# A change to a kernel

A Trainium2 kernel in raw Bass. Each change is traced through the code before it is run; then its result is given, and at the end why.

## The inputs

The reference program's inputs, by name, type and shape:

~~~text
dense_ctx: float32 [1024, 16]
ids: int32 [1024, 24]
tbl_0: float32 [1000, 16]
tbl_1: float32 [125000, 16]
tbl_2: float32 [125000, 16]
tbl_3: float32 [1250, 16]
tbl_4: float32 [1000, 16]
tbl_5: float32 [12500, 16]
tbl_6: float32 [1250, 16]
tbl_7: float32 [12500, 16]
tbl_8: float32 [1000, 16]
tbl_9: float32 [1250, 16]
tbl_10: float32 [1000, 16]
tbl_11: float32 [1250, 16]
tbl_12: float32 [12500, 16]
tbl_13: float32 [1250, 16]
tbl_14: float32 [1000, 16]
tbl_15: float32 [1250, 16]
tbl_16: float32 [1250, 16]
tbl_17: float32 [12500, 16]
tbl_18: float32 [1000, 16]
tbl_19: float32 [125000, 16]
tbl_20: float32 [125000, 16]
tbl_21: float32 [125000, 16]
tbl_22: float32 [1250, 16]
tbl_23: float32 [125000, 16]
W_top1: float32 [208, 512]
b_top1: float32 [512]
W_top2: float32 [512, 256]
b_top2: float32 [256]
W_top3: float32 [256, 1]
L0_rec_W0: float32 [576, 64]
L0_rec_W1: float32 [1536, 64]
L0_rec_W2: float32 [1536, 64]
~~~

## The kernel

This version passes the check below. Lines that stand in the diff are not repeated here, as marked.

~~~python
from contextlib import ExitStack
import numpy as np
import concourse.bass as bass
from concourse import mybir
F32 = mybir.dt.float32
BF16 = mybir.dt.bfloat16
I32 = mybir.dt.int32
ALU = mybir.AluOpType
ACT = mybir.ActivationFunctionType
AX_X = mybir.AxisListType.X
P = 128
B, F, D = 1024, 24, 16
H = 64
TILES = B // P
COLS = D * P
BLK = 512
HALF = 2 * BLK
PARTS = 3
FP = PARTS * F
N1 = 512
N2 = 256
JS = F // 2 + 1
J_CHUNK = P // F
# ... lines 24 to 69 stand in the diff
MLP_OUTS = [(layer, g, m) for layer, g in ((0, 0), (0, 1), (1, 0), (0, 2), (1, 1), (2, 0), (1, 2), (2, 1), (2, 2))
            for m in range(MLP_M[layer])]
GK = 4
GROUPS = P // 8
NC = L2_CHUNKS + 1
def build_tower(nc, ids, tables, w0a, w0b, w1, w2, wt1a, wt1b, bt1, wt2, bt2, wt3, dense_t, sel_in,
                mask_in, ident_in, out):
    with ExitStack() as ctx:
        def sb(name, shape, dt=F32):
            return ctx.enter_context(nc.sbuf_tensor(name, shape, dt))
        def sem(name):
            return ctx.enter_context(nc.semaphore(name))
        sel = sb("sel", [FP, SEL_COLS], BF16)
        mask = sb("mask", [P, 8])
        ident = sb("ident", [P, P])
        ident_b = sb("ident_b", [P, P], BF16)
        w0_a = sb("w0_a", [COMMON_ROWS, L1_CHUNKS, H])
        w0_b = sb("w0_b", [COMMON_ROWS, L1_CHUNKS, H])
        w0 = sb("w0", [COMMON_ROWS, L1_CHUNKS, H])
        w1_sb = sb("w1_sb", [P, L2_CHUNKS, H])
        w2_sb = sb("w2_sb", [P, L2_CHUNKS, H])
        wt1a_sb = sb("wt1a_sb", [P, N1])
        wt1b_sb = sb("wt1b_sb", [H + D, N1])
        wt2_sb = sb("wt2_sb", [P, N1 // P, N2])
        wt3_sb = sb("wt3_sb", [P, N2 // P])
        bt1_sb = sb("bt1_sb", [P, N1 // P])
        bt2_sb = sb("bt2_sb", [P, N2 // P])
        ids_sb = sb("ids_sb", [P, TILES, F], I32)
        emb = [sb(f"emb{s}", [P, F * D]) for s in range(2)]
        rest = sb("rest", [P, F * D])
# ... lines 100 to 107 stand in the diff
        x0diag = sb("x0diag", [P, GROUPS, 2, 8, NC])
        gram = sb("gram", [P, NC, P])
        z23 = sb("z23", [P, B])
        z1 = sb("z1", [P, 2 * TILES, BLK // D])
        zin_b = sb("zin_b", [H + D, B])
# ... lines 113 to 124 stand in the diff
        misc = ctx.enter_context(nc.psum_tensor("misc", [P, BLK], F32))
        xt_bank = [bank[0:FP, :].bitcast(BF16) for bank in (misc, acc1)]
        const_in = sem("const_in")
        mlp_in = sem("mlp_in")
        ids_in = sem("ids_in")
        const_done = sem("const_done")
        gathered = [sem(f"gathered{s}") for s in range(2)]
        split_step = sem("split_step")
        misc_ready = sem("misc_ready")
# ... lines 134 to 141 stand in the diff
        z1_done = sem("z1_done")
        x2_done = sem("x2_done")
        z1_copied = sem("z1_copied")
        mlp_ready = sem("mlp_ready")
        mlp_done = sem("mlp_done")
        stored = sem("stored")
        def item(i, n):
            return PRO + PER_STEP * i + n
        def plan(i):
            return MIDDLE if not isinstance(i, int) else FIRST if i == 0 else FINAL if i == TILES - 1 else MIDDLE
# ... lines 152 to 158 stand in the diff
            return list(plan(i).side.values()).index(("xt", 1))
        def has_next(i):
            return not (isinstance(i, int) and i == TILES - 1)
        def has_last(i):
            return not (isinstance(i, int) and i == 0)
        def x1_bank(tile, h):
            return misc if isinstance(tile, int) and tile == 0 and h == 1 else acc1
        def after(eng, s, value):
            if not (isinstance(value, int) and value <= 0):
                eng.wait_ge(s, value)
        def cols(h, half):
            return slice((2 * h + half) * BLK, (2 * h + half + 1) * BLK)
        def group_cols(t, k):
            return t[:, k * P:(k + 1) * P]
        def steps(eng, body):
            body(0, 0)
            with eng.Fori(0, (TILES - 2) // 2) as turn:
# ... lines 176 to 188 stand in the diff
            eng.wait_ge(split_step, 4 * t + 2)
            eng.tensor_copy(parts[:, :, F:2 * F], r).then_inc(split_step, 1)
            eng.wait_ge(split_step, 4 * t + 3)
            eng.tensor_tensor(parts[:, :, 2 * F:3 * F], r, parts[:, :, F:2 * F], ALU.subtract)\
                .then_inc(split_step, 1)
        block = ctx.enter_context(nc.Block())
        @block.sync
        def _(sp):
            sp.dma_start(ids_sb[:, :, :], ids.rearrange("(t p) f -> p t f", p=P)).then_inc(ids_in, 16)
            for dst, src in ((sel, sel_in), (ident, ident_in), (mask, mask_in), (w0_a, w0a), (w0_b, w0b),
                             (w1_sb, w1), (w2_sb, w2)):
                sp.dma_start(dst[:], src).then_inc(const_in, 16)
# ... lines 201 to 221 stand in the diff
        @block.gpsimd
        def _(pool):
            def gather(t):
                e3 = emb[t % 2][:, :].rearrange("p (f d) -> p f d", f=F)
                if t >= 2:
                    pool.wait_ge(split_step, 4 * (t - 1))
                for f in range(F):
                    pool.indirect_dma_start(
                        out=e3[:, f, :], out_offset=None, in_=tables[f],
# ... lines 231 to 240 stand in the diff
            dve.tensor_tensor(w0[:, :, :], w0_a[:, :, :], w0_b[:, :, :], ALU.add).then_inc(const_done, 1)
            for k in range(GROUPS):
                last = dve.tensor_copy(x0diag[:, k, :, :, L2_CHUNKS],
# ... lines 244 to 252 stand in the diff
            def sum_x1(tile, h):
# ... lines 254 to 262 stand in the diff
                product(n, what, spread[n % 2], 0, n % PAIR_BUFS)
# ... lines 264 to 289 stand in the diff
            def copy(dst, src):
                return act.activation(dst, src, ACT.Copy)
            def take(number, what, slot, i):
                kind, r = what
                act.wait_ge(misc_ready, number + 1)
                if kind == "xt":
                    copy(x0parts[1 - slot][:, :].rearrange("p (k d r) -> p d k r", d=D, r=8)[:, r * 8:(r + 1) * 8],
                         xt_bank[r].rearrange("p (d k r) -> p d k r", d=8, r=8)).then_inc(misc_free, 1)
                elif kind == "x0t":
                    x0 = misc[:, 0:GROUPS * F].rearrange("p (k e c) -> p k e c", k=GROUPS, e=2)
                    for b in range(8):
                        last = act.activation(x0diag[:, :, :, b, 0:L2_CHUNKS], x0, ACT.Copy, scale=mask[:, b:b + 1])
                    last.then_inc(misc_free, 1)
                elif kind == "x2t":
                    copy(x2t[:, r * 8:(r + 1) * 8, :].rearrange("p (e k) h -> p k e h", e=2),
                         misc[:, :].rearrange("p (k e h) -> p k e h", k=4, e=2)).then_inc(misc_free, 1)
                elif kind == "z3":
                    at = (i - 1) * P
                    act.wait_ge(misc_free, number)
                    copy(z23[0:H, bass.ds(at, P)], gram[0:H, L2_CHUNKS, :])
                    for b in range(2):
                        last = copy(z23[H:P, bass.ds(at + b * (P // 2), P // 2)], misc[b * H:(b + 1) * H, 0:P // 2])
                    last.then_inc(misc_free, 1)
# ... lines 313 to 332 stand in the diff
            act.wait_ge(const_in, 16 * 7)
            copy(ident_b[:, :], ident[:, :]).then_inc(const_done, 1)
# ... lines 335 to 348 stand in the diff
                        take(rounds(i) + rnd, side[n], slot, i)
                        rnd += 1
                    if has_next(i):
# ... lines 352 to 369 stand in the diff
                    take(base + o, TAIL_ROUNDS[o], 0, TILES)
                at, n = MLP_COLS[g]
                act.wait_ge(mlp_ready, o + 1)
                if layer == 2:
                    for b in range(2):
                        last = copy(y[:, at + b * n // 2:at + (b + 1) * n // 2], bank(o)[b * H:b * H + 1, 0:n // 2])
                    last.then_inc(mlp_done, 1)
                else:
                    hidden, bias = ((h1, bt1_sb), (h2_rows, bt2_sb))[layer]
                    act.activation(hidden(m)[:, at:at + n], bank(o)[:, 0:n], ACT.Relu,
                                   bias=bias[:, m:m + 1]).then_inc(mlp_done, 1)
        @block.tensor
        def _(pe):
            def spread_x0(first, rows, src, h, ring):
                for half in range(2):
                    last = pe.matmul(spread[ring][0:rows, half * BLK:(half + 1) * BLK], sel[:, first:first + rows],
# ... lines 386 to 407 stand in the diff
                    pe.wait_ge(z1_done, 2 * i + 2)
                else:
                    after(pe, misc_free, number)
                if what[0] == "x2t":
                    pe.wait_ge(x2_done, 2 * i)
            def side_round(what, slot, i):
                kind, r = what
                if kind == "xt":
                    pe.wait_ge(split_step, 4 * (i + 1) + 4)
                    for d in range(8):
                        last = pe.transpose(xt_bank[r][:, d * P:(d + 1) * P], parts[:, r * 8 + d, :], ident_b[:, :])
                elif kind == "x0t":
                    for k in range(GROUPS):
                        last = pe.matmul(misc[:, k * F:(k + 1) * F], group_cols(x0parts[slot][:, :], k),
                                         sel[:, SEL_FIELDS:SEL_FIELDS + F], start=True, stop=True)
                elif kind == "x2t":
                    for k in range(4):
                        last = pe.transpose(misc[:, k * P:(k + 1) * P], group_cols(x2[:, r, :], k), ident[:, :])
                elif kind == "z3":
                    for c in range(L2_CHUNKS):
                        for b in range(2):
                            last = pe.matmul(misc[b * H:(b + 1) * H, 0:P // 2], w2_sb[:, c, :],
                                             gram[:, c, b * (P // 2):(b + 1) * (P // 2)],
                                             start=(c == 0), stop=(c == L2_CHUNKS - 1))
                else:
                    for k in range(GK):
                        for e in range(2):
                            last = pe.matmul(misc[e * H:(e + 1) * H, k * 8 * NC:(k + 1) * 8 * NC],
                                             x2t[:, r * GK + k, :], x0diag[:, r * GK + k, e, :, :],
                                             start=True, stop=True)
                last.then_inc(misc_ready, 1)
            pe.wait_ge(const_done, 3)
            side_round(("xt", 0), 1, -1)
            side_round(("xt", 1), 1, -1)
# ... lines 442 to 457 stand in the diff
                rnd = 0
                uses = plan(i).spreads
                for n, what in enumerate(items):
                    late = n in side and side[n][0] == "x2t"
                    if n in side:
                        if not has_last(i) and rnd == 0:
                            pe.wait_ge(z1_done, 2)
# ... lines 465 to 493 stand in the diff
            steps(pe, body)
            count = len(L2_ITEMS)
            for n in range(count - LAG, count):
                contract(item(TILES - 1, n), L2_ITEMS[n], TILES - 1, n % PAIR_BUFS)
            base = rounds(TILES - 1) + len(SIDE_LAST)
            pe.wait_ge(mlp_in, 16 * 7)
            pe.wait_ge(z1_copied, 2)
            for o, (layer, g, m) in enumerate(MLP_OUTS):
                if o < len(TAIL_ROUNDS):
                    side_waits(base + o, TAIL_ROUNDS[o], TILES)
                    side_round(TAIL_ROUNDS[o], 0, TILES)
                at, n = MLP_COLS[g]
                if layer == 0 and g == 2:
                    pe.wait_ge(misc_free, base + len(TAIL_ROUNDS))
                after(pe, mlp_done, o - 3)
                if layer > 0:
                    pe.wait_ge(mlp_done, MLP_OUTS.index((layer - 1, g, MLP_M[layer - 1] - 1)) + 1)
                if layer == 0:
                    pe.matmul(bank(o)[:, 0:n], wt1b_sb[:, m * P:(m + 1) * P], zin_b[:, at:at + n],
                              start=True, stop=False)
                    last = pe.matmul(bank(o)[:, 0:n], wt1a_sb[:, m * P:(m + 1) * P], z23[:, at:at + n],
                                     start=False, stop=True)
                elif layer == 1:
                    for k in range(N1 // P):
                        last = pe.matmul(bank(o)[:, 0:n], wt2_sb[:, k, m * P:(m + 1) * P], h1(k)[:, at:at + n],
                                         start=(k == 0), stop=(k == N1 // P - 1))
                else:
                    for k in range(N2 // P):
                        for b in range(2):
                            last = pe.matmul(bank(o)[b * H:b * H + 1, 0:n // 2], wt3_sb[:, k:k + 1],
                                             h2[:, k, at + b * n // 2:at + (b + 1) * n // 2],
                                             start=(k == 0), stop=(k == N2 // P - 1))
                last.then_inc(mlp_ready, 1)
def selectors():
    sel = np.zeros((PARTS, F, SEL_COLS), mybir.dt.np(BF16))
    for c in range(L1_CHUNKS):
        for m in range(L1_ROWS[c]):
# ... lines 531 to 536 stand in the diff
def layer1_rows(w):
    w = w.reshape(F, F, H)
    a = np.zeros((L1_CHUNKS, J_CHUNK, F, H), w.dtype)
    b = np.zeros((L1_CHUNKS, J_CHUNK, F, H), w.dtype)
    for j in range(JS):
        for f in range(F):
            g = (f + j) % F
            a[j // J_CHUNK, j % J_CHUNK, f] = w[f, g]
# ... lines 545 to 550 stand in the diff
    x = {k: np.asarray(v) for k, v in inputs.items()}
    w0a, w0b = layer1_rows(x["L0_rec_W0"])
    wt1 = x["W_top1"]
    group = np.arange(P)[:, None] % 8 == np.arange(8)[None, :]
    arrays = {
# ... lines 556 to 562 stand in the diff
        "bt1": x["b_top1"].reshape(N1 // P, P).T,
        "wt2": x["W_top2"].reshape(N1 // P, P, N2).transpose(1, 0, 2),
        "bt2": x["b_top2"].reshape(N2 // P, P).T,
        "wt3": x["W_top3"].reshape(N2 // P, P).T,
        "dense_t": x["dense_ctx"].T,
        "sel": selectors(),
        "mask": group.astype(np.float32),
        "ident": np.eye(P, dtype=np.float32),
    }
    for f in range(F):
        arrays[f"tbl_{f}"] = x[f"tbl_{f}"]
    arrays = {k: np.ascontiguousarray(v) for k, v in arrays.items()}
    nc = bacc.Bacc("TRN2", target_bir_lowering=False, num_devices=1)
    ap = {k: nc.dram_tensor(f"in_{k}", v.shape, mybir.dt.from_np(v.dtype), kind="ExternalInput").ap()
          for k, v in arrays.items()}
    out = nc.dram_tensor("out_y", (B, 1), F32, kind="ExternalOutput").ap()
    build_tower(nc, ap["ids"], [ap[f"tbl_{f}"] for f in range(F)], ap["w0a"], ap["w0b"], ap["w1"],
                ap["w2"], ap["wt1a"], ap["wt1b"], ap["bt1"], ap["wt2"], ap["bt2"], ap["wt3"], ap["dense_t"],
                ap["sel"], ap["mask"], ap["ident"], out)
    got = run_bass_kernel_spmd(nc, [{f"in_{k}": v for k, v in arrays.items()}], core_ids=[0])
    return got.results[0]["out_y"]
~~~

## The check

Each version is built for the chip and then run in the instruction-level simulator with its race detector on. The run must end, and the outputs must be finite and agree with the reference within bounds. A version can fail by a data race, a semaphore race, a deadlock, NaN or inf, wrong values, a read of memory that it has not written, or a refusal by the build. The simulator fills memory that was never written with NaN and refuses most reads of bytes that still belong to an earlier tile. The race detector takes semaphore waits and drains, with what follows from them, as order. Queue order serves between TensorE's matmuls and transposes, except in the row-tile case below; on another engine it does not order a compute instruction's write after an earlier compute instruction's read, whatever the distance. It also counts as data races, when nothing orders them, two engines on one PSUM bank and 32-partition quadrant, reads included; two matmuls from different row tiles of one tiling mode into one bank and quadrant; and two Pool instructions in which different Q7 cores both read or both write the same 16 partitions, the cores being counted from each operand's start partition. A wait on an engine's compute instruction covers its earlier compute instructions. Most reads of SBUF or PSUM bytes last written under another tensor's name are refused, padding included.

## Change 1, to the kernel above

~~~diff
--- before.py
+++ after.py
@@ -24,46 +24,56 @@
 L1_CHUNKS = -(-JS // J_CHUNK)
 L1_ROWS = [F * min(J_CHUNK, JS - J_CHUNK * c) for c in range(L1_CHUNKS)]
 COMMON_ROWS = J_CHUNK * F
-L2_CHUNKS = F // 2
+FIELD_GROUPS, FIELDS = 3, 8
+UNIT_GROUPS, UNITS = 4, 16
+L2_CHUNKS = FIELD_GROUPS * UNIT_GROUPS
 SEL_L1 = 0
 SEL_COMMON = SEL_L1 + L1_CHUNKS * COMMON_ROWS
-SEL_FIELDS = SEL_COMMON + COMMON_ROWS
+SEL_ROWS = SEL_COMMON + COMMON_ROWS
+SEL_FIELDS = SEL_ROWS + FIELD_GROUPS * P
 SEL_COLS = SEL_FIELDS + F
-L2_ITEMS = [("L2", c, h) for c in range(L2_CHUNKS) for h in range(2)]
-L1_ITEMS = [[("L1", c, h) for c in range(L1_CHUNKS)] for h in range(2)]
-L1_AT = [(10, 12, 13), (20, 22, 23)]
-def full_step():
-    places = {n: what for half, ns in zip(L1_ITEMS, L1_AT) for what, n in zip(half, ns)}
-    rest = iter(L2_ITEMS)
-    return [places[n] if n in places else next(rest) for n in range(len(L2_ITEMS) + len(places))]
-FULL = full_step()
-PER_STEP = len(FULL)
-FIRST_ITEMS = L1_ITEMS[0] + L1_ITEMS[1]
-PRO = len(FIRST_ITEMS)
+L2_ITEMS = [("L2", g, j, h) for h in range(2) for g in range(FIELD_GROUPS) for j in range(UNIT_GROUPS)]
+L1_ITEMS = [("L1", c, 0, h) for h in range(2) for c in range(L1_CHUNKS)]
+SETS = 2 * FIELD_GROUPS
 LAG = 3
 PAIR_BUFS = 6
-AHEAD = 1
-DMA_BUFS = 4
-assert L2_CHUNKS % DMA_BUFS == 0
-COMMON_AT = (6, 8)
-COMMON_AT_FIRST = (9, 10)
-SIDE = {3: ("xt", 0), 4: ("xt", 1), 6: ("x2t", 0), 9: ("x2t", 1), 11: ("gram", 0), 13: ("gram", 1),
-        15: ("gram", 2), 17: ("gram", 3), 19: ("x0t", 0), 23: ("z3", 0)}
-SIDE_FIRST = {6: ("xt", 0), 7: ("xt", 1), 23: ("x0t", 0)}
+PRO = len(L1_ITEMS)
+class Plan:
+    def __init__(self, l1_at=(), common_at=(), common_slot=(), side=(), split_at=None, place={}):
+        self.side, self.split_at, self.common_at = dict(side), split_at, common_at
+        rest = iter(L2_ITEMS)
+        places = dict(zip(l1_at, L1_ITEMS))
+        count = len(L2_ITEMS) + len(l1_at)
+        self.items = [places[n] if n in places else next(rest) for n in range(count)]
+        self.sets = [[n for n, w in enumerate(self.items) if w[0] == "L2" and (w[3], w[1]) == (k // 3, k % 3)]
+                     for k in range(SETS)]
+        self.l1_last = [max((n for n, w in enumerate(self.items) if w[0] == "L1" and w[3] == h), default=None)
+                        for h in range(2)]
+        uses = [(max(0, ns[0] - 1), k % 2, ("rows", k)) for k, ns in enumerate(self.sets)]
+        uses += [(at, slot, ("common", h)) for h, (at, slot) in enumerate(zip(common_at, common_slot))]
+        for n in l1_at:
+            live = sum(ns[0] <= n for ns in self.sets) - 1
+            uses.append((n - 1, (live + 1) % 2, ("item", n)))
+        self.spreads = sorted(uses, key=lambda use: use[0])
+        self.uses = [use for _, _, use in self.spreads]
+        self.slots = {use: slot for _, slot, use in self.spreads}
+        self.before = {}
+        last = {}
+        for use in self.uses:
+            self.before[use] = last.get(self.slots[use])
+            last[self.slots[use]] = use
+    def source(self, n):
+        return ("item", n) if self.items[n][0] == "L1" else ("rows", 3 * self.items[n][3] + self.items[n][1])
+SIDE = {3: ("xt", 0), 5: ("xt", 1), 7: ("x2t", 0), 9: ("x2t", 1), 11: ("gram", 0), 13: ("gram", 1),
+        15: ("gram", 2), 17: ("gram", 3), 19: ("x0t", 0), 24: ("z3", 0)}
+SIDE_FIRST = {7: ("xt", 0), 8: ("xt", 1), 23: ("x0t", 0)}
 SIDE_LAST = {n: s for n, s in SIDE.items() if s[0] != "xt"}
-class Plan:
-    def __init__(self, items, common_at, side):
-        self.items, self.common_at, self.side = items, common_at, side
-        uses = [(at, ("common", h)) for h, at in enumerate(common_at)]
-        uses += [(max(0, n - AHEAD), ("item", n)) for n, what in enumerate(items) if what[0] == "L1"]
-        self.spreads = sorted(uses)
-        self.uses = [use for _, use in self.spreads]
-        self.l1_last = [max((n for n, w in enumerate(items) if w[0] == "L1" and w[2] == h), default=None)
-                        for h in range(2)]
-MIDDLE = Plan(FULL, COMMON_AT, SIDE)
-FIRST = Plan(FULL, COMMON_AT_FIRST, SIDE_FIRST)
-FINAL = Plan(L2_ITEMS, (), SIDE_LAST)
-assert FIRST.uses[-2:] == MIDDLE.uses[-2:]
+MIDDLE = Plan((11, 14, 16, 21, 23, 27), (6, 9), (0, 1), SIDE, 0)
+FIRST = Plan((15, 18, 20, 24, 26, 27), (10, 13), (1, 0), SIDE_FIRST, 5)
+FINAL = Plan(side=SIDE_LAST)
+PER_STEP = len(MIDDLE.items)
+assert FIRST.items[-LAG:] == MIDDLE.items[-LAG:] and PER_STEP % PAIR_BUFS == 0 and PRO % PAIR_BUFS == 0
+SUM_AT = 4
 TAIL_ROUNDS = [("x2t", 0), ("x2t", 1)] + [("gram", r) for r in range(4)] + [("z3", 0)]
 MLP_COLS = [(0, BLK), (BLK, B - P - BLK), (B - P, P)]
 MLP_M = [N1 // P, N2 // P, 1]
@@ -100,8 +110,8 @@
         parts = sb("parts", [P, D, FP], BF16)
         x0parts = [sb(f"x0parts{s}", [FP, COLS], BF16) for s in range(2)]
         common = sb("common", [COMMON_ROWS, COLS])
-        x1 = [sb(f"x1_{s}", [P, COLS]) for s in range(2)]
-        spread_in = [sb(f"spread_in{s}", [P, COLS]) for s in range(DMA_BUFS)]
+        x1 = sb("x1", [P, 2, BLK])
+        units = [sb(f"units{s}", [P, UNIT_GROUPS, COLS]) for s in range(2)]
         pairs = [sb(f"pairs{s}", [P, HALF]) for s in range(PAIR_BUFS)]
         x2 = sb("x2", [P, 2, BLK])
         x2t = sb("x2t", [P, GROUPS, H])
@@ -113,12 +123,12 @@
         h2 = sb("h2", [P, N2 // P, B])
         y = sb("y", [1, B])
         def h1(m):
-            return x1[m // 2][:, (m % 2) * B:(m % 2 + 1) * B]
+            return units[0][:, m, 0:B]
         def h2_rows(m):
             return h2[:, m, :]
         def bank(n):
             return spread[n // 2 % 2][:, n % 2 * BLK:(n % 2 + 1) * BLK]
-        x0_dram = [nc.dram_tensor(f"x0_dram{s}", (F, COLS), F32).ap() for s in range(2)]
+        x1_dram = [nc.dram_tensor(f"x1_dram{h}", (H, HALF), F32).ap() for h in range(2)]
         spread = [ctx.enter_context(nc.psum_tensor(f"spread{s}", [P, HALF], F32)) for s in range(2)]
         acc2 = ctx.enter_context(nc.psum_tensor("acc2", [P, 2, BLK], F32))
         acc1 = ctx.enter_context(nc.psum_tensor("acc1", [P, BLK], F32))
@@ -134,8 +144,8 @@
         misc_free = sem("misc_free")
         spread_ready = sem("spread_ready")
         common_done = sem("common_done")
-        x0_stored = [sem(f"x0_stored{s}") for s in range(2)]
-        spread_landed = [sem(f"spread_landed{s}") for s in range(DMA_BUFS)]
+        x1_stored = sem("x1_stored")
+        units_in = [[[sem(f"units_in{s}_{h}_{j}") for j in range(UNIT_GROUPS)] for h in range(2)] for s in range(2)]
         pairs_done = sem("pairs_done")
         main_done = sem("main_done")
         x1_done = sem("x1_done")
@@ -152,7 +162,7 @@
         def spread_number(i, use):
             return (2 + PRO) + len(MIDDLE.uses) * i + plan(i).uses.index(use)
         def spread_slot(i, use):
-            return plan(i).uses.index(use) % 2
+            return plan(i).slots[use]
         def rounds(i):
             return 2 if isinstance(i, int) and i == 0 else 2 + len(SIDE_FIRST) + len(SIDE) * (i - 1)
         def last_transpose(i):
@@ -176,13 +186,11 @@
                 body(turn * 2 + 1, 1)
                 body(turn * 2 + 2, 0)
             body(TILES - 1, 1)
-        def split(eng, t):
-            src = emb[t % 2][:, :].rearrange("p (f d) -> p d f", f=F)
+        def split(eng, t, par):
+            src = emb[par][:, :].rearrange("p (f d) -> p d f", f=F)
             r = rest[:, :].rearrange("p (d f) -> p d f", f=F)
-            eng.wait_ge(gathered[t % 2], (t // 2 + 1) * 16 * F)
-            if t > 0:
-                before = 2 if t == 1 else rounds(t - 2) + last_transpose(t - 2) + 1
-                eng.wait_ge(misc_ready, before)
+            eng.wait_ge(gathered[par], (t - par) * (8 * F) + 16 * F)
+            after(eng, common_done, 2 * t)
             eng.tensor_copy(parts[:, :, 0:F], src).then_inc(split_step, 1)
             eng.wait_ge(split_step, 4 * t + 1)
             eng.tensor_tensor(r, src, parts[:, :, 0:F], ALU.subtract).then_inc(split_step, 1)
@@ -201,21 +209,22 @@
             for dst, src in ((wt1a_sb[:, :], wt1a), (wt1b_sb[:, :], wt1b), (wt2_sb[:, :, :], wt2), (wt3_sb[:, :], wt3),
                              (bt1_sb[:, :], bt1), (bt2_sb[:, :], bt2), (zin_b[H:H + D, :], dense_t)):
                 sp.dma_start(dst, src).then_inc(mlp_in, 16)
-            def body(i, slot):
-                items = plan(i).items
-                for c in range(L2_CHUNKS):
-                    if c >= DMA_BUFS:
-                        sp.wait_ge(pairs_done, item(i, items.index(("L2", c - DMA_BUFS, 1))) + 1)
-                    elif has_last(i):
-                        last_use = FULL.index(("L2", L2_CHUNKS + c - DMA_BUFS, 1)) - PER_STEP
-                        sp.wait_ge(pairs_done, item(i, last_use) + 1)
-                    if c == 0:
-                        sp.wait_ge(x0_stored[slot], (i - slot) * 8 + 16)
-                    for e in range(2):
-                        sp.dma_start(spread_in[c % DMA_BUFS][e * H:(e + 1) * H, :],
-                                     x0_dram[slot][2 * c + e:2 * c + e + 1, :].to_broadcast([H, COLS]))\
-                            .then_inc(spread_landed[c % DMA_BUFS], 16)
-            steps(sp, body)
+            def spread_units(t, slot, h):
+                sp.wait_ge(x1_done, 2 * t + h + 1)
+                for half in range(2):
+                    sp.dma_start(x1_dram[h][:, half * BLK:(half + 1) * BLK], x1[half * H:(half + 1) * H, h, :])\
+                        .then_inc(x1_stored, 16)
+                sp.wait_ge(x1_stored, 64 * t + 32 * (h + 1))
+                for j in range(UNIT_GROUPS):
+                    if t >= 2:
+                        last = MIDDLE.items.index(("L2", FIELD_GROUPS - 1, j, h))
+                        sp.wait_ge(pairs_done, item(t - 2, last) + 1)
+                    rows = x1_dram[h][j * UNITS:(j + 1) * UNITS, :].rearrange("v (u c) -> v u c", u=1)
+                    sp.dma_start(units[slot][:, j, h * HALF:(h + 1) * HALF], rows.to_broadcast([UNITS, FIELDS, HALF]))\
+                        .then_inc(units_in[slot][h][j], 16)
+            for t in range(TILES):
+                for h in range(2):
+                    spread_units(t, t % 2, h)
             sp.wait_ge(mlp_done, len(MLP_OUTS))
             sp.dma_start(out.rearrange("b o -> o b"), y[:, :]).then_inc(stored, 16)
             sp.wait_ge(stored, 16)
@@ -231,10 +240,8 @@
                         in_offset=bass.IndirectOffsetOnAxis(ap=ids_sb[:, t, f:f + 1], axis=0),
                     ).then_inc(gathered[t % 2], 16)
             pool.wait_ge(ids_in, 16)
-            gather(0)
-            for t in range(1, TILES):
+            for t in range(TILES):
                 gather(t)
-                split(pool, t)
         @block.vector
         def _(dve):
             dve.wait_ge(const_in, 16 * 7)
@@ -244,9 +251,9 @@
                                        mask[:, :].rearrange("p (a b) -> p a b", a=1).to_broadcast([P, 2, 8]))
             last.then_inc(const_done, 1)
             def product(number, what, source, slot, buf):
-                layer, c, h = what
+                layer, c, j, h = what
                 rows = P if layer == "L2" else L1_ROWS[c]
-                other = x1[slot] if layer == "L2" else common
+                other = units[slot][:, j, :] if layer == "L2" else common
                 after(dve, main_done, number - PAIR_BUFS + 1)
                 dve.tensor_tensor(pairs[buf][0:rows, :], source[0:rows, :],
                                   other[0:rows, h * HALF:(h + 1) * HALF], ALU.mult).then_inc(pairs_done, 1)
@@ -254,9 +261,9 @@
                 dve.tensor_reduce(z1[:, bass.ds(tile * 2 + h, 1), :].rearrange("p a (k r) -> p (a k) r", r=8),
                                   x1_bank(tile, h)[:, :].rearrange("p (k d r) -> p k r d", d=D, r=8),
                                   AX_X, ALU.add).then_inc(z1_done, 1)
-            split(dve, 0)
-            for n, what in enumerate(FIRST_ITEMS):
-                dve.wait_ge(common_done, what[2] + 1)
+            split(dve, 0, 0)
+            for n, what in enumerate(L1_ITEMS):
+                dve.wait_ge(common_done, what[3] + 1)
                 if n == 5:
                     dve.wait_ge(x1_done, 1)
                 dve.wait_ge(spread_ready, 2 + n + 1)
@@ -264,26 +271,25 @@
                 if n == 5:
                     sum_x1(0, 0)
             def body(i, slot):
-                z1_at = plan(i).l1_last[0] + LAG + 3 if has_next(i) else None
+                z1_at = plan(i).l1_last[0] + LAG + 2 if has_next(i) else None
                 for n, what in enumerate(plan(i).items):
-                    layer, c, h = what
-                    if c == 0 and layer == "L2":
-                        dve.wait_ge(x1_done, 2 * i + h + 1)
-                    if c == 0 and layer == "L1":
-                        dve.wait_ge(common_done, 2 * (i + 1) + h + 1)
+                    layer, c, j, h = what
+                    if n == plan(i).split_at:
+                        split(dve, i + 1, 1 - slot)
+                    if n == SUM_AT:
+                        dve.wait_ge(x1_done, 2 * i + 2)
+                        sum_x1(i, 1)
                     if n == z1_at:
                         dve.wait_ge(x1_done, 2 * (i + 1) + 1)
-                    if layer == "L2":
-                        source = spread_in[c % DMA_BUFS][:, h * HALF:(h + 1) * HALF]
-                        dve.wait_ge(spread_landed[c % DMA_BUFS], 32 * (L2_CHUNKS // DMA_BUFS * i + c // DMA_BUFS + 1))
-                    else:
-                        source = spread[spread_slot(i, ("item", n))]
-                        dve.wait_ge(spread_ready, spread_number(i, ("item", n)) + 1)
-                    product(item(i, n), what, source, slot, n % PAIR_BUFS)
-                    if what == ("L2", 0, 1):
-                        sum_x1(i, 1)
-                    if n == z1_at:
                         sum_x1(i + 1, 0)
+                    if layer == "L1" and c == 0:
+                        dve.wait_ge(common_done, 2 * (i + 1) + h + 1)
+                    if layer == "L2" and c == 0:
+                        dve.wait_ge(units_in[slot][h][j], (i - slot) * 8 + 16)
+                    use = plan(i).source(n)
+                    if layer == "L1" or j == 0:
+                        dve.wait_ge(spread_ready, spread_number(i, use) + 1)
+                    product(item(i, n), what, spread[spread_slot(i, use)], slot, n % PAIR_BUFS)
             steps(dve, body)
         @block.scalar
         def _(act):
@@ -313,20 +319,13 @@
                 else:
                     copy(gram[:, :, r * GK * 8:(r + 1) * GK * 8],
                          misc[:, 0:GK * 8 * NC].rearrange("p (b c) -> p c b", c=NC)).then_inc(misc_free, 1)
-            def take_common(number, buf, h, tile, slot):
-                if h == 0:
-                    after(act, x0_stored[1 - slot], (tile - 1 + slot) * 8)
+            def take_common(number, buf, h):
                 act.wait_ge(spread_ready, number + 1)
                 copy(common[:, h * HALF:(h + 1) * HALF], spread[buf][0:COMMON_ROWS, :]).then_inc(common_done, 1)
-                if h == 1:
-                    act.wait_ge(common_done, 2 * tile + 2)
-                    act.dma_start(x0_dram[slot], common[0:F, :]).then_inc(x0_stored[slot], 16)
-            def take_x1(last_item, h, slot, bank):
+            def take_x1(last_item, tile, h, bank):
+                after(act, x1_stored, 64 * (tile - 1) + 32 * (h + 1))
                 act.wait_ge(main_done, last_item + 1)
-                for half in range(2):
-                    for dup in range(2):
-                        last = copy(x1[slot][dup * H:(dup + 1) * H, cols(h, half)], bank[half * H:(half + 1) * H, :])
-                last.then_inc(x1_done, 1)
+                copy(x1[:, h, :], bank[:, :]).then_inc(x1_done, 1)
             def take_x2(last_item, h):
                 act.wait_ge(main_done, last_item + 1)
                 copy(x2[:, h, :], acc2[:, h, :]).then_inc(x2_done, 1)
@@ -335,14 +334,14 @@
             take(0, ("xt", 0), 1, 0)
             take(1, ("xt", 1), 1, 0)
             for h in range(2):
-                take_common(h, h, h, 0, 0)
+                take_common(h, h, h)
             for h in range(2):
-                take_x1(3 * h + 2, h, 0, x1_bank(0, h))
+                take_x1(3 * h + 2, 0, h, x1_bank(0, h))
             def body(i, slot):
                 side = plan(i).side
                 if has_last(i):
-                    take_x2(item(i, -2), 0)
                     take_x2(item(i, -1), 1)
+                x2_at = plan(i).sets[FIELD_GROUPS - 1][-1]
                 rnd = 0
                 for n in range(len(plan(i).items) + LAG):
                     if n in side:
@@ -352,18 +351,19 @@
                         for h in range(2):
                             if n == plan(i).common_at[h]:
                                 use = ("common", h)
-                                take_common(spread_number(i, use), spread_slot(i, use), h, i + 1, 1 - slot)
+                                take_common(spread_number(i, use), spread_slot(i, use), h)
                         for h in range(2):
                             if n == plan(i).l1_last[h] + LAG:
-                                take_x1(item(i, plan(i).l1_last[h]), h, 1 - slot, acc1)
+                                take_x1(item(i, plan(i).l1_last[h]), i + 1, h, acc1)
+                    if n == x2_at + LAG:
+                        take_x2(item(i, x2_at), 0)
             steps(act, body)
             act.wait_ge(z1_done, 2 * TILES)
             for half in range(2):
                 copy(zin_b[0:H, :].rearrange("p (t e b) -> p e t b", e=2, b=BLK // D)[:, half],
                      z1[half * H:(half + 1) * H, :, :]).then_inc(z1_copied, 1)
             act.wait_ge(mlp_in, 16 * 7)
-            for h in range(2):
-                take_x2(item(TILES - 1, len(L2_ITEMS) - 2 + h), h)
+            take_x2(item(TILES - 1, len(L2_ITEMS) - 1), 1)
             base = rounds(TILES - 1) + len(SIDE_LAST)
             for o, (layer, g, m) in enumerate(MLP_OUTS):
                 if o < len(TAIL_ROUNDS):
@@ -386,22 +386,23 @@
                                      src[:, cols(h, half)], start=True, stop=True)
                 last.then_inc(spread_ready, 1)
             def spread_item(what, x0_next, ring):
-                _, c, h = what
+                _, c, _, h = what
                 spread_x0(SEL_L1 + c * COMMON_ROWS, L1_ROWS[c], x0_next, h, ring)
             def contract(number, what, tile, buf):
-                layer, c, h = what
-                if c == 0 and layer == "L2":
+                layer, c, j, h = what
+                first, final = (c, j) == (0, 0), (c, j) == ((FIELD_GROUPS - 1, UNIT_GROUPS - 1) if layer == "L2"
+                                                            else (L1_CHUNKS - 1, 0))
+                if first and layer == "L2":
                     after(pe, x2_done, 2 * (tile - 1) + h + 1)
-                if c == 0 and layer == "L1" and not (isinstance(tile, int) and tile == 0):
+                if first and layer == "L1" and not (isinstance(tile, int) and tile == 0):
                     pe.wait_ge(z1_done, 2 * tile + h)
                 pe.wait_ge(pairs_done, number + 1)
-                chunks = L2_CHUNKS if layer == "L2" else L1_CHUNKS
                 for half in range(2):
                     rows = P if layer == "L2" else L1_ROWS[c]
-                    w = w1_sb[:, c, :] if layer == "L2" else w0[0:rows, c, :]
+                    w = w1_sb[:, c * UNIT_GROUPS + j, :] if layer == "L2" else w0[0:rows, c, :]
                     acc = acc2[:, h, :] if layer == "L2" else x1_bank(tile, h)
                     last = pe.matmul(acc[half * H:(half + 1) * H, :], w, pairs[buf][0:rows, half * BLK:(half + 1) * BLK],
-                                     start=(c == 0), stop=(c == chunks - 1))
+                                     start=first, stop=final)
                 last.then_inc(main_done, 1)
             def side_waits(number, what, i):
                 if what == ("xt", 1):
@@ -442,16 +443,16 @@
             pe.wait_ge(misc_free, 2)
             for h in range(2):
                 spread_x0(SEL_COMMON, COMMON_ROWS, x0parts[0], h, h)
-            for n, what in enumerate(FIRST_ITEMS):
+            for n, what in enumerate(L1_ITEMS):
                 if n < 2:
                     pe.wait_ge(common_done, n + 1)
                 else:
                     pe.wait_ge(pairs_done, n - 1)
                 spread_item(what, x0parts[0], n % 2)
                 if n >= LAG:
-                    contract(n - LAG, FIRST_ITEMS[n - LAG], 0, (n - LAG) % PAIR_BUFS)
+                    contract(n - LAG, L1_ITEMS[n - LAG], 0, (n - LAG) % PAIR_BUFS)
             for n in range(PRO - LAG, PRO):
-                contract(n, FIRST_ITEMS[n], 0, n % PAIR_BUFS)
+                contract(n, L1_ITEMS[n], 0, n % PAIR_BUFS)
             def body(i, slot):
                 side = plan(i).side
                 items = plan(i).items
@@ -465,29 +466,31 @@
                         side_waits(rounds(i) + rnd, side[n], i)
                         if not late:
                             side_round(side[n], slot, i)
-                    for q, (place, use) in enumerate(uses):
+                    for place, buf, use in uses:
                         if place != n:
                             continue
-                        if q < 2 and not has_last(i):
-                            pe.wait_ge(pairs_done, item(i, q - 2) + 1)
-                        elif q < 2:
-                            pe.wait_ge(pairs_done, item(i, MIDDLE.uses[q - 2][1] - PER_STEP) + 1)
-                        elif uses[q - 2][1][0] == "item":
-                            pe.wait_ge(pairs_done, item(i, uses[q - 2][1][1]) + 1)
+                        earlier = plan(i).before[use]
+                        if earlier is None:
+                            pe.wait_ge(pairs_done, item(i, buf - 2) + 1)
+                        elif earlier[0] == "item":
+                            pe.wait_ge(pairs_done, item(i, earlier[1]) + 1)
+                        elif earlier[0] == "rows":
+                            pe.wait_ge(pairs_done, item(i, plan(i).sets[earlier[1]][-1]) + 1)
                         else:
-                            pe.wait_ge(common_done, 2 + 2 * i + uses[q - 2][1][1] + 1)
-                        buf = spread_slot(i, use)
+                            pe.wait_ge(common_done, 2 + 2 * i + earlier[1] + 1)
                         if use[0] == "common":
                             if use[1] == 0:
                                 pe.wait_ge(misc_free, rounds(i) + last_transpose(i) + 1)
                             spread_x0(SEL_COMMON, COMMON_ROWS, x0parts[1 - slot], use[1], buf)
+                        elif use[0] == "rows":
+                            spread_x0(SEL_ROWS + use[1] % FIELD_GROUPS * P, P, x0parts[slot], use[1] // FIELD_GROUPS, buf)
                         else:
                             spread_item(items[use[1]], x0parts[1 - slot], buf)
                     if n >= LAG:
                         old = items[n - LAG]
                         contract(item(i, n - LAG), old, i if old[0] == "L2" else i + 1, (n - LAG) % PAIR_BUFS)
                     elif has_last(i):
-                        contract(item(i, n - LAG), FULL[n - LAG], i - 1, (n - LAG) % PAIR_BUFS)
+                        contract(item(i, n - LAG), MIDDLE.items[n - LAG], i if MIDDLE.items[n - LAG][0] == "L1" else i - 1, (n - LAG) % PAIR_BUFS)
                     if late:
                         side_round(side[n], slot, i)
                     rnd += n in side
@@ -531,6 +534,9 @@
             sel[:, (m % F + J_CHUNK * c + m // F) % F, SEL_L1 + c * COMMON_ROWS + m] = 1
     for m in range(COMMON_ROWS):
         sel[:, m % F, SEL_COMMON + m] = 1
+    for g in range(FIELD_GROUPS):
+        for m in range(P):
+            sel[:, g * FIELDS + m % FIELDS, SEL_ROWS + g * P + m] = 1
     for m in range(F):
         sel[:, 2 * (m % L2_CHUNKS) + m // L2_CHUNKS, SEL_FIELDS + m] = 1
     return sel.reshape(FP, SEL_COLS)
@@ -545,6 +551,9 @@
             if 0 < j < F // 2:
                 b[j // J_CHUNK, j % J_CHUNK, f] = w[g, f]
     return [np.ascontiguousarray(x.reshape(L1_CHUNKS, COMMON_ROWS, H).transpose(1, 0, 2)) for x in (a, b)]
+def layer2_rows(w):
+    w = w.reshape(FIELD_GROUPS, FIELDS, UNIT_GROUPS, UNITS, H)
+    return w.transpose(3, 1, 0, 2, 4).reshape(P, L2_CHUNKS, H)
 def kernel(**inputs):
     import concourse.bacc as bacc
     from concourse.bass_utils import run_bass_kernel_spmd
@@ -556,7 +565,7 @@
         "ids": x["ids"],
         "w0a": w0a,
         "w0b": w0b,
-        "w1": x["L0_rec_W1"].reshape(L2_CHUNKS, P, H).transpose(1, 0, 2),
+        "w1": layer2_rows(x["L0_rec_W1"]),
         "w2": x["L0_rec_W2"].reshape(L2_CHUNKS, P, H).transpose(1, 0, 2),
         "wt1a": wt1[H:3 * H],
         "wt1b": np.concatenate([wt1[0:H], wt1[3 * H:]]),
~~~

### Trace

1. Hunks, in order.
- Constants and `Plan`: L2 items become `("L2", g, j, h)` with h outermost, `SIDE` moves z3 from 23 to 24, and plans carry their own spread slots.
- Buffers: `x1` shrinks, `units` replaces `spread_in`, and `h1` moves to `units[0]`. `x1_dram` replaces `x0_dram`, and semaphores `x1_stored` and `units_in` are new.
- `split` runs on DVE and waits on `common_done`.
- SP: `spread_units` stores x1 and broadcasts it back.
- Pool only gathers.
- DVE: products read `spread` and `units`; `split_at` and `SUM_AT` are new.
- ACT: `take_common`, `take_x1` and `take_x2` are rescheduled.
- PE: "rows" spreads, slot waits, contraction flags.
- Host: `SEL_ROWS` and `layer2_rows`.

2. Plan numbers. `L2_ITEMS` has 24 entries and `L1_ITEMS` 6, so `PRO` = 6. MIDDLE and FIRST have 30 items and 30 % 6 = 0. `FINAL = Plan(side=SIDE_LAST)` has no L1 items, so its `count` is 24 and its indices run 0..23. MIDDLE's L1 positions are 11, 14, 16, 21, 23 and 27, giving `l1_last` = [16, 27]; FIRST's is [20, 27]. The last three items of both are L1 at 27 and then two L2, so that assert holds.

3. Does SBUF still hold it? `x1` and `spread_in` were 16 + 32 KiB; `x1` is now 4 KiB and `units` 64 KiB, so growth is about 20 KiB plus 768 bytes of `sel`. The declared buffers sum to about 188,200 bytes per partition: units 65,536, pairs 24,576, x0diag 13,312, x0parts and common and h2 8,192 each, gram 6,656, and the remainder smaller. The Trainium skill's SBUF page gives about 208 KiB usable, roughly 213,000 bytes. It fits by more than 20 KiB.

4. `split(eng, t, par)`. Tile 2 waits `gathered[0]` for 2·8F + 16F = 32F, which is two full gathers. Can it overwrite `parts` while PE still transposes the previous tile? `common_done >= 2t` follows the common spread of tile t-1. That spread follows `pe.wait_ge(misc_free, rounds(i) + last_transpose(i) + 1)`, which follows the transposes. The same chain passes the previous split's last `split_step`, covering `rest`. Pool's `split_step >= 4(t-1)` covers `emb`, since tile t-2 ends at 4(t-1).

5. `x1` and `x1_dram`. For t = 0, h = 0, SP waits `x1_done` 1, stores two halves (+32), then waits `x1_stored` 32. For h = 1 the value is 64, and for t = 1, h = 0 it is 96. Every wait asks for the complete sum and no store is issued before the previous pair is awaited. ACT's rewrite waits 64(t-1) + 32(h+1), the matching store.

Can the next tile's store overwrite `x1_dram[h]` while tile t's broadcasts read it? The store needs `x1_done` for t+1, which needs main_done of L1 item 16 (h = 0) or 27 (h = 1) of step t. In MIDDLE DVE has already waited `units_in[slot][h][j]` for j = 0..3 at positions 0..3 for h = 0, and at 13, 15, 17 and 18 for h = 1. In FIRST these are 0..3 and 12, 13, 14, 16. All four broadcasts have therefore landed; ordered.

6. `units` reuse. Tile t waits `pairs_done` of the g = 2 product of the same j and h in tile t-2, which is the last reader of that block. `units_in` for tile 2 expects 2·8 + 16 = 32, two increments of 16 on a private semaphore, and the second cannot start before the first was consumed. In the tail `h1` overwrites `units[0]`, last read in tile 6 and far behind through main_done.

7. `z1` reads. At n = 4 DVE waits `x1_done` 2i+2. For a middle step, PE contracts item 27 of step i-1 at n = 0, ACT copies it at the end of its previous body, and DVE gets past 4 without needing anything later. In step 0, PE holds misc until `z1_done` 2 at n = 7, and DVE reaches n = 4 earlier.

8. Side rounds must be met by both PE and ACT. ACT walks `for n in range(len(plan(i).items) + LAG)`. PE walks `for n, what in enumerate(items)`. For MIDDLE, position 24 is below 30 on both engines. For FINAL, PE walks 0..23 and ACT walks 0..26. `SIDE_LAST` keeps `24: ("z3", 0)`. The question is whether PE issues that round anywhere else.

9. In PE's body `side_round(side[n], slot, i)` is called only under `n in side` with n from `enumerate(items)`. The diff shows the loop down to `rnd += n in side`, and `steps(pe, body)` comes next. After it PE contracts the last three items, then waits `mlp_in` and `pe.wait_ge(z1_copied, 2)`, and only then begins `TAIL_ROUNDS`. Thus PE skips the step-7 z3 round.

10. Counts for i = 7. `SIDE_LAST` has eight rounds: x2t twice, gram four times, x0t, z3. `rounds(7)` = 2 + 3 + 10·6 = 65. PE issues seven rounds and `misc_ready` reaches 72. ACT at n = 24 has `rnd` = 7 and calls `take(72, ("z3", 0), ...)`, whose `act.wait_ge(misc_ready, number + 1)` asks for 73.

Could a later PE round supply 73? The first is TAIL_ROUNDS[0], behind `z1_copied >= 2`. `z1_copied` is incremented only by ACT's copies after `steps(act, body)`, behind the blocked wait. ACT waits for PE and PE for ACT, with no third producer. In the old code z3 sat at 23, the last index of FINAL, so it was reached.

11. Remaining places. `take_x2(item(i, x2_at), 0)` has `x2_at` = 11 in FINAL, taken at n = 14, before the blockage. `("rows", k)` uses `before[use]` waits on the last product of the preceding set or the common copy, per slot. `layer2_rows` orders row p as unit·8 + field, matching `m % FIELDS` in the selector and the broadcast of 16 units by 8. No earlier fault appears there.

12. Weighing. The stall is certain on every schedule and arrives in the last tile; nothing earlier was found to race, and the build sees legal operands. The forecast is a hang: ACT at misc_ready 73 and PE at `z1_copied`, with SP waiting on `mlp_done` behind them.

Verdict before the run: it deadlocks (chance of passing: 3 in 100).

### Result

The version deadlocked.

~~~text
DeadlockException: Deadlock detected!
simulate(): machine quiescent with 5 timeline(s) still parked — deadlock:
  Core 0: ACT waits for PE, PE waits for ACT.
  The program has branches, so an instruction said to be still to come may never run.
  Core 0: ACT is stuck at I-1781 (EventSemaphore, just before kernel.py:297): misc_ready (Sem107) is 72 and must be >= 73. PE I-2963 (Matmult, kernel.py:426) would add 1, but comes 4 instructions after I-2959, where PE is stuck; 6 more instructions would add to it.
  Core 0: PE is stuck at I-2959 (EventSemaphore, just before kernel.py:426): z1_copied (Sem133) is 0 and must be >= 2. ACT I-1786 (Activation, kernel.py:297) would add 1, but comes 4 instructions after I-1781, where ACT is stuck; 1 more instruction would add to it.
  Core 0: PL is stuck at I-3135 (EventSemaphore, just after kernel.py:238): barrier_Pool_Activation_PE_DVE_SP_gather (Sem96) is 1 and must be >= 4. ACT I-3126 (Drain, just after kernel.py:297) would add 1, but comes 43 instructions after I-1781, where ACT is stuck; 2 more instructions would add to it.
  Core 0: SP is stuck at I-244 (DMACopy, kernel.py:229): mlp_done (Sem135) is 0 and must be >= 21. ACT I-1794 (Activation, kernel.py:379) would add 1, but comes 9 instructions after I-1781, where ACT is stuck; 20 more instructions would add to it.
  Core 0: DVE is stuck at I-3131 (EventSemaphore, just after kernel.py:258): barrier_Pool_Activation_PE_DVE_SP_release (Sem97) is 0 and must be >= 1. PL I-3136 (EventSemaphore) would add 4, but comes 1 instruction after I-3135, where PL is stuck.
~~~

## Trying a fix

Step 10 of the trace found this fault: ACT's `misc_ready` wait, at 72 of 73, is the z3 round of `FINAL`, and PE sits at `z1_copied` 0 of 2. The repair tried here places that round at an index both walks reach, at most 23.

~~~diff
--- before.py
+++ after.py
@@ -68,5 +68,5 @@
         15: ("gram", 2), 17: ("gram", 3), 19: ("x0t", 0), 24: ("z3", 0)}
 SIDE_FIRST = {7: ("xt", 0), 8: ("xt", 1), 23: ("x0t", 0)}
-SIDE_LAST = {n: s for n, s in SIDE.items() if s[0] != "xt"}
+SIDE_LAST = {min(n, len(L2_ITEMS) - 1): s for n, s in SIDE.items() if s[0] != "xt"}
 MIDDLE = Plan((11, 14, 16, 21, 23, 27), (6, 9), (0, 1), SIDE, 0)
 FIRST = Plan((15, 18, 20, 24, 26, 27), (10, 13), (1, 0), SIDE_FIRST, 5)
~~~

`FINAL` now has z3 at 23, a key no other round holds, so PE issues all eight rounds, `misc_ready` reaches 73 and `base` stays 73. `MIDDLE` keeps 24. The x0t round at 19 is freed before z3 starts, and z3 reads a finished `gram`. The tail is run for the first time: `h1` in `units[0]` and `take_x2` for h = 1 look ordered through `pairs_done` and `main_done`. A hidden value or race fault remains the risk. Chance of passing: 90 in 100.

The patched version passed the check.

The run confirms that z3 at index 23 of `FINAL` lets both engines finish the tail; the patched version was not run on a chip. The patch cures the fault and keeps `MIDDLE` at 24, so it gives up nothing of the change. The printed code shows no other place to mend. The clamp serves because only z3 lies past index 23: two keys beyond it would fall on one, and the dictionary would drop a round.

## Why change 1 failed

The rule that decides the case comes from the code: both engines must visit every side index of a plan. PE visits only the item indices, while ACT makes `LAG` extra trips. Before the change z3 stood at 23, `FINAL`'s last index, which protected these lines. A chip would be harmed: these semaphore waits cannot be met, which the Trainium skill's hang page lists as a cause of hangs. A chip run was not made.

The trace in hindsight. The forecast was right, and by the real cause. Steps 8 to 10 decided it, and they hold. Step 11 misstates the slot waits. In MIDDLE, `("rows", 3)` to `("rows", 5)` follow an L1 item in their slot, so PE waits there for that item's product, not for a set's last product or the common copy. In every plan `("rows", 0)` and `("rows", 1)` have no earlier use in the plan, so PE waits for products -2 and -1, counted back from the step's start. Those waits are in the code and cover the slots' last readers, so the closure stands. Step 5 gives L1 item 16 for h = 0 in every step, but in FIRST it is item 20; that is still behind positions 0..3, so the order holds. The patched version changes only the z3 index of `SIDE_LAST`, so its pass agrees, for this check, with the closures on space, `split`, `x1_dram`, `units` and `z1`. Step 6 is wrong for tile 2 in saying that the wait names the g = 2 product of the same j and h: its index comes from `MIDDLE.items.index`, while step 0 runs FIRST, where some of those products stand earlier. A recount shows MIDDLE's places for group 2 are never earlier than FIRST's, so its closure stands.

To carry over. When a table of side rounds keyed by item index is shared by plans of different lengths, compare the keys that each plan keeps with the last index that both the producing and the consuming loop reach in that plan, above all where one loop runs some extra trips.
